# A change to a kernel

A Trainium2 kernel in raw Bass. Each change is traced through the code before it is run; then its result is given, and at the end why.

## The inputs

From the reference program:

~~~python
kernel_name = 'mk_prb_d1_jaxref_r4_a31bfd'
_drawn_inputs = setup_inputs
def setup_inputs(seed: int=0):
    np.random.seed(seed)
    _w = jnp.asarray
    def _L0_attn_setup():
        import jax, jax.numpy as jnp
        import numpy as np
        import math
        B, L, D_MODEL = (2, 512, 256)
        NUM_HEADS = 16
        FEATURE_DIM = 16
        HEAD_DIM = D_MODEL // NUM_HEADS
        EPS = 1e-12
        def taylor_exp(x):
            d = x.shape[-1]
            r2 = math.sqrt(2.0)
            rd = math.sqrt(d)
            rrd = math.sqrt(rd)
            x2 = (x[..., :, None] * x[..., None, :]).reshape(*x.shape[:-1], d * d) / r2
            ones = jnp.ones_like(x[..., :1])
            return jnp.concatenate([ones, x / rrd, x2 / rd], axis=-1)
        key = jax.random.key(seed)
        k0, k1, k2, k3, k4 = jax.random.split(key, 5)
        hidden_states = jax.random.normal(k0, (B, L, D_MODEL), dtype=jnp.float32)
        s = 1.0 / math.sqrt(D_MODEL)
        Wq = jax.random.normal(k1, (FEATURE_DIM * NUM_HEADS, D_MODEL), dtype=jnp.float32) * s
        Wk = jax.random.normal(k2, (FEATURE_DIM * NUM_HEADS, D_MODEL), dtype=jnp.float32) * s
        Wv = jax.random.normal(k3, (NUM_HEADS * HEAD_DIM, D_MODEL), dtype=jnp.float32) * s
        Wo = jax.random.normal(k4, (D_MODEL, NUM_HEADS * HEAD_DIM), dtype=jnp.float32) * s
        return {'hidden_states': hidden_states, 'Wq': Wq, 'Wk': Wk, 'Wv': Wv, 'Wo': Wo}
    _L0_attn_in = _L0_attn_setup()
    def _L0_ffn_setup():
        import jax, jax.numpy as jnp
        import numpy as np
        E = 8
        TOP_K = 2
        DIM = 256
        HID = 512
        key = jax.random.key(seed)
        k1, k2, k3, k4, k5 = jax.random.split(key, 5)
        s = 0.02
        x = jax.random.normal(k1, (2, 512, DIM), dtype=jnp.float32)
        Wg = jax.random.normal(k2, (DIM, E), dtype=jnp.float32) * s
        W1 = jax.random.normal(k3, (E, DIM, HID), dtype=jnp.float32) * s
        W2 = jax.random.normal(k4, (E, DIM, HID), dtype=jnp.float32) * s
        W3 = jax.random.normal(k5, (E, HID, DIM), dtype=jnp.float32) * s
        return {'x': x, 'Wg': Wg, 'W1': W1, 'W2': W2, 'W3': W3}
    _L0_ffn_in = _L0_ffn_setup()
    _d = {'L0_attn_hidden_states': _L0_attn_in['hidden_states'], 'L0_attn_Wq': _L0_attn_in['Wq'], 'L0_attn_Wk': _L0_attn_in['Wk'], 'L0_attn_Wv': _L0_attn_in['Wv'], 'L0_attn_Wo': _L0_attn_in['Wo'], 'L0_ffn_Wg': _L0_ffn_in['Wg'], 'L0_ffn_W1': _L0_ffn_in['W1'], 'L0_ffn_W2': _L0_ffn_in['W2'], 'L0_ffn_W3': _L0_ffn_in['W3']}
    _x0 = _d['L0_attn_hidden_states']
    _d['L0_attn_hidden_states'] = jax.random.normal(jax.random.fold_in(jax.random.key(seed), 1), (8, 512, 256), dtype=_x0.dtype)
    del _x0
    return _d
def setup_inputs(seed=0):
    import zlib
    import numpy as np
    out = dict(_drawn_inputs(seed))
    spreads = {}
    factors = {'L0_ffn_Wg': 3.884, 'L0_ffn_W1': 3.387, 'L0_ffn_W2': 3.356, 'L0_ffn_W3': 3.354}
    for name, (base, spread) in spreads.items():
        noise = np.random.default_rng([zlib.crc32(name.encode()), seed]).standard_normal(out[name].shape)
        drawn = base * np.exp(spread * noise) if base else spread * noise
        out[name] = jnp.asarray(drawn.astype(out[name].dtype))
    for name, factor in factors.items():
        out[name] = (out[name] * factor).astype(out[name].dtype)
    return out
~~~

## The kernel

This version passes the check below. Parts that the changes do not touch are left out, as marked.

~~~python
from contextlib import ExitStack
import concourse.bass as bass
from concourse import mybir
P = 128
NTOK = 4096
D = 256
NB = NTOK // P
NBATCH = 8
NE = 8
HID = 512
H = 16
NT = 2 * NB + NE - 1
NEG = -3.0e38
HA = 17
GR = 4
XW = D + NE + 8
VW = D + NE
PAIRS = 2 * NTOK // NBATCH
SPARE = 2 * NTOK
LAST = NBATCH - 1
NQ = 4 * NBATCH
UNITS = 11
W12_BY_POOL = (12, 14)
W12_WITH = {(1, 0): 0, (1, 2): 1, (2, 0): 2, (2, 2): 3, (3, 0): 4, (3, 2): 5, (4, 0): 6, (4, 2): 7, (6, 2): 8,
            (7, 2): 9, (7, 3): 10}
F32 = mybir.dt.float32
BF16 = mybir.dt.bfloat16
F32R = mybir.dt.float32r
I32 = mybir.dt.int32
U32 = mybir.dt.uint32
ALU = mybir.AluOpType
ACT = mybir.ActivationFunctionType
AX = mybir.AxisListType
PARTS = ((0, 0), (0, 1), (1, 0))
def slot_a(n):
    return [("v", 0, i) for i in range(4)] + [("C", 0, 0)] if n == 0 else []
def slot_b(n):
    b, qd = divmod(n, 4)
    steps = [("T", b, 0)] if qd == 0 else []
    if n:
        steps.append(("t", (n - 1) // 4, (n - 1) % 4))
    if qd == 0:
        steps.append(("c", b, 2))
    elif qd == 1:
        steps += [("x", b + 1, 0), ("x", b + 1, 1)] if b < LAST else []
    elif qd == 2:
        steps += [("c", b + 1, 0)] if b < LAST else []
    else:
        steps.append(("y", b, 0))
        steps += [("c", b + 1, 1)] if b < LAST else []
    return steps
def slot_c(n):
    b, qd = divmod(n, 4)
    if qd == 0:
        return ([("y", b - 1, 1)] if b else []) + [("c", b, 3)] + ([("r", 0, 0)] if b == 0 else [])
    if qd == 1:
        return ([("o", b - 1, 0)] if b else []) + ([("v", b + 1, 0), ("v", b + 1, 1)] if b < LAST else [])
    if qd == 2:
        return ([("v", b + 1, 2), ("v", b + 1, 3)] if b < LAST else [("G", 0, 0)]) + ([("o", b - 1, 1)] if b else [])
    return [("C", b + 1, 0), ("r", b + 1, 0)] if b < LAST else []
def sends_with(n):
    b, qd = divmod(n, 4)
    if b == 0:
        return (b, 4 * qd - 4, 4 * qd) if qd in (1, 2) else None
    return (b, 4 * qd, 4 * qd + 4) if qd < 2 else None
FIRST = (("x", 0, 0), ("x", 0, 1), ("c", 0, 0), ("c", 0, 1))
END = (("t", LAST, 3), ("y", LAST, 1), ("o", LAST, 0), ("o", LAST, 1))
def misc_uses():
    table, used = {}, [0, 0, 0]
    steps = list(FIRST)
    for n in range(NQ):
        steps += slot_a(n) + slot_b(n) + slot_c(n)
    for i, key in enumerate(steps + list(END)):
        used[i % 3] += 1
        table[key] = (i % 3, used[i % 3])
    return table, used
def pool_units(n):
    return sum(1 for u in W12_BY_POOL if u < n)
def build(nc, x, wqk, wv, wo, w12, w3, out):
    with ExitStack() as ctx:
        s = {}
        def signals(*names):
            for n in names:
                s[n] = ctx.enter_context(nc.semaphore(n))
        org = -(-nc.sbuf_base // 64) * 64
        room = (nc.sbuf_usable_end - org) // 32 * 8
        class Region:
            def __init__(self, lo, hi):
                self.at, self.hi = lo, hi
            def take(self, name, words, dt=F32, shape=None):
                lo, self.at = self.at, self.at + -(-words // 8) * 8
                assert self.at <= self.hi, (name, self.at, self.hi)
                n = words * 2 if dt == BF16 else words
                t = nc.alloc_sbuf_tensor_at(name, [P, n], dt, offset=org + 4 * lo)[:, :]
                if shape is None:
                    return t
                dims = "abcdef"[:len(shape)]
                return t.rearrange(f"p ({' '.join(dims)}) -> p {' '.join(dims)}", **dict(zip(dims, shape)))
        keep = Region(0, 344)
        ident = keep.take("ident", P)
        glist = keep.take("glist", 72, I32)
        texp = keep.take("texp", 72, I32)
        km = keep.take("km", 2)
        pidx = keep.take("pidx", 2, I32)
        pf = keep.take("pf", 2)
        warm = keep.take("warm", 1)
        A0 = room - 49152
        B0, D0, E0 = A0 + 8192, A0 + 16384, A0 + 32768
        W3h = Region(A0, B0).take("w3h", 8192, F32R, (NE * 4, D))
        W3l = Region(B0, D0).take("w3l", 8192, F32R, (NE * 4, D))
        W3r = Region(B0, D0).take("w3r", 8192, F32, (NE * 4, D))
        W12h = Region(D0, E0).take("w12h", 16384, F32R, (NE * 4, HID))
        W12l = Region(E0, room).take("w12l", 16384, F32R, (NE * 4, HID))
        W12r = Region(E0, room).take("w12r", 16384, F32, (NE * 4, HID))
        banks = ctx.enter_context(nc.psum_tensor("banks", [P, 8, 512], F32))
        rm = Region(344, A0)
        xg = rm.take("xg", GR * XW, F32, (GR, XW))
        xgh = rm.take("xgh", 256, F32R, (2, P))
        xgl = rm.take("xgl", 256, F32R, (2, P))
        hs = rm.take("hs", 512)
# ... lines 121 to 127 left out
        CT = rq.take("CT", 16, F32, (4, 4))
# ... lines 129 to 132 left out
        cum = rq.take("cum", 72, F32, (NE + 1, NE))
        gap = rq.take("gap", 64, F32, (NBATCH, NE))
        cb = rq.take("cb", NE)
        off = rq.take("off", NE)
        sel = rq.take("sel", 64, F32, (NBATCH, NE))
        cumt = rq.take("cumt", NE)
        gapt = rq.take("gapt", NE)
        rown = rq.take("rown", P)
        lists = rq.take("lists", P)
        def w3_hi(n, e):
            return Region(A0 + 1024 * n, A0 + 1024 * e)
        def w3_lo(n, e):
            return Region(B0 + 1024 * n, B0 + 1024 * e)
        def w12_hi(n):
            return Region(D0 + 1024 * n, D0 + 1024 * n + 1024)
        def w12_lo(n):
            return Region(E0 + 1024 * n, E0 + 1024 * n + 1024)
        Qs = [w3_hi(2 * g, 2 * g + 2).take(f"Qs{g}", 512) for g in range(2)]
        T0 = [w3_lo(2 * u, 2 * u + 2).take(f"T0{u}", 2048, F32, (4, 512)) for u in range(2)]
# ... lines 152 to 161 left out
        gt8 = rr.take("gt8", 64, F32, (NE, NE))
        step8 = rr.take("step8", 64, F32, (NBATCH, NE))
        iota = rr.take("iota", P)
        i128 = rr.take("i128", 32)
        ge8 = rr.take("ge8", 64, F32, (NE, NE))
        L = rr.take("L", 32, F32, (4, NE))
# ... lines 168 to 208 left out
        xs_d = nc.dram_tensor("xs_scr", (SPARE + P, XW), F32, kind="Internal").ap()
        xin = x.rearrange("(b i p) c -> b p i c", i=4, p=P)
        ores = out[0:NTOK, :].rearrange("(b i p) c -> b p i c", i=4, p=P)
        signals("c_ones", "c_id", "c_z", "c_cs0", "c_below", "c_one", "c_onesb", "c_trib", "c_iota", "c_ids", "c_p",
                "c_km", "c_b4", "d_z", "d_wqk", "d_wv", "d_wo", *(f"d_xc{i}" for i in range(4)),
                *(f"d_x{i}" for i in range(4)), "d_xs0", "d_xs1", *(f"d_o{i}" for i in range(4)),
                *(f"d_w{i}" for i in range(16)), *(f"d_t{i}" for i in range(NE)),
                "v_bn", "v_ag", "v_nt", "v_id", "c_pad", "v_xn", "p_x", "a_xh", "a_wa", "v_wa", "p_qk", "p_v",
                "p_s", "a_s", "g_mk", "p_av", "v_yw", "p_c", "p_ct", "p_t", "v_rd", "v_yn", "p_y", "a_yt", "p_o",
                "m0", "m1", "m2", "a_wh", "v_wl", "g_wl", "a_th", "v_tl",
                "v_rt", "v_M", "p_rk", "v_d", "a_ex", "v_slots", "v_te", "v_cw", "v_spare", "v_li", "p_gl", *(f"d_g{i}" for i in range(GR)), "p_gt", "a_gt", "v_gt", "p_h", "p_g",
                "a_si", "v_mu", "p_st", "a_st", "v_st", "p_yo", "v_yo", "d_sc")
        MISC, USED = misc_uses()
        def done(e, *key):
            m, n = MISC[key]
            e.wait_ge(s[f"m{m}"], n)
        def release(i, *key):
            i.then_inc(s[f"m{MISC[key][0]}"], 1)
        def bank(*key):
            return banks[:, 5 + MISC[key][0], :]
        def bb(ap, n=NB):
            return ap.unsqueeze(2).to_broadcast([P, n, NE])
        def be(ap, n=NB):
            return ap.unsqueeze(1).to_broadcast([P, n, NE])
        def unit(n):
            return slice(2 * n, 2 * n + 2)
        def rows(n):
            return slice(4 * n, 4 * n + 4)
        def x_landed(e, b):
            e.wait_ge(s[f"d_x{b % 4}"], 16 * (b // 4 + (b % 4 != 0)))
        def out_sent(e, b):
            e.wait_ge(s[f"d_o{b % 4}"], 32 * (b // 4 + 1))
        def sync_program(e):
# ... lines 242 to 245 left out
            e.wait_ge(s["v_spare"], 1)
            e.dma_start(xs_d[SPARE:SPARE + P, :], zero[:]).then_inc(s["d_z"], 16)
            e.dma_start(out[NTOK:NTOK + P, :], zero[:, 0:D]).then_inc(s["d_z"], 16)
            def store_out(b, h):
                done(e, "o", b, h)
                e.dma_start(ores[b][:, 2 * h:2 * h + 2, :], xa[b % 4][:, 2 * h:2 * h + 2, :]).then_inc(s[f"d_o{b % 4}"], 16)
            def load_w12(n):
                e.dma_start(W12r[:, unit(n), :], w12[:, unit(n), :]).then_inc(s[f"d_w{n}"], 16)
            def load_w3(n):
                e.dma_start(W3r[:, rows(n), :], w3[:, rows(n), :]).then_inc(s[f"d_t{n}"], 16)
            for b in range(NBATCH):
                if b == 0:
                    e.wait_ge(s["v_wa"], 3)
                if b < 4:
                    load_w12(2 * b)
                if b == LAST:
                    e.wait_ge(s["p_qk"], 4 * NBATCH)
                    load_w12(11)
                if b:
                    store_out(b - 1, 0)
                if b == LAST - 1:
                    e.wait_ge(s["p_v"], 4 * NBATCH)
                    load_w12(9)
                if b == LAST:
                    load_w12(12)
                if b:
# ... lines 272 to 274 left out
                if b:
                    out_sent(e, b - 1)
                    if b + 3 < NBATCH:
                        e.dma_start(xa[(b + 3) % 4][:], xin[b + 3]).then_inc(s[f"d_x{(b + 3) % 4}"], 16)
                if b == 5:
                    load_w12(8)
                elif b == 6:
                    load_w12(10)
            e.wait_ge(s["p_av"], NQ - 1)
            load_w3(0)
            load_w3(1)
            load_w12(13)
            e.wait_ge(s["p_av"], NQ)
            load_w3(2)
            store_out(LAST, 0)
            store_out(LAST, 1)
            load_w3(3)
            e.wait_ge(s["a_th"], 2)
            load_w3(4)
            e.wait_ge(s["p_t"], NQ)
            load_w3(5)
            e.wait_ge(s["a_th"], 3)
            done(e, "G", 0, 0)
            e.wait_ge(s["v_te"], 1)
            load_w3(6)
            e.wait_ge(s["p_o"], 2 * NBATCH)
            load_w12(14)
            e.wait_ge(s["a_th"], 4)
            load_w3(7)
            out_sent(e, LAST)
            load_w12(15)
        def gpsimd_program(e):
# ... lines 307 to 326 left out
            def mask(n):
                for v, sq in ((T0[n % 2][:, :, 0:P], 2), (T1[:, :, 0:P], 4), (T1[:, :, 384:512], 4), (T2[:, :, 0:P], 5)):
                    e.wait_ge(s["a_s"], 5 * n + sq)
                    e.affine_select(out=v, in_=v, pattern=[[0, 4], [1, P]], compare_op=ALU.is_ge, fill=-1.0, base=0,
                                    channel_multiplier=-1).then_inc(s["g_mk"], 1)
            def send(b, i0, i1):
                e.wait_ge(s["v_xn"], b + 1)
                e.wait_ge(s["v_id"], b + 1)
                e.wait_ge(s["v_slots"], b + 1)
                e.wait_ge(s["v_cw"], b + 1)
                for i in range(i0, i1):
                    k, blk = divmod(i, 4)
                    e.indirect_dma_start(xs_d, bass.IndirectOffsetOnAxis(slots[:, k, 4 * b + blk:4 * b + blk + 1].bitcast(U32), 0),
                                         xb[b % 2][:, blk, :], None).then_inc(s[f"d_xs{b % 2}"], 16)
            for n in range(NQ):
                mask(n)
                if sends_with(n):
                    send(*sends_with(n))
            def gather(t):
                if t >= GR:
                    e.wait_ge(s["d_sc"], 16 * (t - GR + 1))
                    e.wait_ge(s["p_gt"], t - GR + 1)
                e.indirect_dma_start(xg[:, t % GR, :], None, xs_d,
                                     bass.IndirectOffsetOnAxis(glist[:, t:t + 1].bitcast(U32), 0)).then_inc(s[f"d_g{t % GR}"], 16)
            def scatter(t):
                e.wait_ge(s["v_yo"], t + 1)
                if t == 0:
                    for b in range(4, NBATCH):
                        out_sent(e, b)
                    e.wait_ge(s["d_z"], 32)
                else:
                    e.wait_ge(s["d_sc"], 16 * t)
                e.indirect_dma_start(out, bass.IndirectOffsetOnAxis(xg[:, t % GR, D + NE:D + NE + 1].bitcast(U32), 0), yo[:, t % 2, :], None,
                                     compute_op=ALU.add).then_inc(s["d_sc"], 16)
            def w12_low(n):
                e.wait_ge(s["a_wh"], n + 1)
                e.tensor_tensor(W12l[:, unit(n), :], W12r[:, unit(n), :], W12h[:, unit(n), :].bitcast(F32),
                                ALU.subtract).then_inc(s["g_wl"], 1)
            done(e, "G", 0, 0)
            e.wait_ge(s["p_s"], 5 * NQ)
            e.wait_ge(s["d_xs0"], 512)
            e.wait_ge(s["d_xs1"], 512)
            e.wait_ge(s["d_z"], 32)
            for t in range(GR):
                gather(t)
            for t in range(NT):
                if t and t + GR <= NT:
                    gather(t + GR - 1)
                if UNITS + t in W12_BY_POOL:
                    w12_low(UNITS + t)
                scatter(t)
            e.wait_ge(s["d_sc"], 16 * NT)
        def scalar_program(e):
# ... lines 380 to 382 left out
            def squares0(n):
                for h in range(2):
                    e.wait_ge(s["p_s"], 5 * n + h + 1)
                    if n >= 2 and h == 0:
                        e.wait_ge(s["p_av"], n - 1)
                    e.activation(T0[n % 2][:, 2 * h:2 * h + 2, :], banks[:, 2 * h:2 * h + 2, :], ACT.Square, scale=0.25,
                                 bias=1.0).then_inc(s["a_s"], 1)
            def squares1(n):
                for h in range(2):
                    e.wait_ge(s["p_s"], 5 * n + h + 3)
                    if n and h == 0:
                        e.wait_ge(s["p_av"], n)
                    e.activation(T1[:, 2 * h:2 * h + 2, :], banks[:, 2 * h:2 * h + 2, :], ACT.Square, scale=0.25,
                                 bias=1.0).then_inc(s["a_s"], 1)
            def squares2(n):
                e.wait_ge(s["p_s"], 5 * n + 5)
                e.activation(T2[:], banks[:, 0:4, 0:256], ACT.Square, scale=0.25, bias=1.0).then_inc(s["a_s"], 1)
            def step(kind, b, k):
                if kind == "x":
                    e.wait_ge(s["p_x"], 2 * b + k + 1)
                    if b:
                        e.wait_ge(s["p_qk"], 4 * b)
                    e.activation(xTh[:, k, :], bank("x", b, k), ACT.Copy).then_inc(s["a_xh"], 1)
                elif kind == "c" and k % 2 == 0:
                    e.wait_ge(s["p_qk"], 4 * b + k + 1)
                    release(e.activation(Qs[k // 2][:], bank("c", b, k), ACT.Copy), "c", b, k)
                elif kind == "C":
                    e.wait_ge(s["p_c"], b + 1)
                    if b:
                        e.wait_ge(s["p_ct"], b)
                    else:
                        e.wait_ge(s["c_cs0"], 1)
                    release(e.activation(Cs[:, :, 0:HA], bank("C", b, 0)[:, 0:4 * HA].rearrange("p (r c) -> p r c", r=4),
                                         ACT.Copy), "C", b, 0)
                elif kind == "y":
                    e.wait_ge(s["p_y"], 2 * b + k + 1)
                    if b:
                        e.wait_ge(s["p_o"], 2 * b)
                    e.activation(yTh[:, k, :], bank("y", b, k), ACT.Copy).then_inc(s["a_yt"], 1)
            def exponent(b):
                e.wait_ge(s["v_d"], b + 1)
                e.activation(gx[:, 0, :], gx[:, 0, :], ACT.Exp).then_inc(s["a_ex"], 1)
            def w12_high(n):
                e.wait_ge(s[f"d_w{n}"], 16)
                e.activation(W12h[:, unit(n), :], W12r[:, unit(n), :], ACT.Copy).then_inc(s["a_wh"], 1)
            def w3_high(n):
                e.wait_ge(s[f"d_t{n}"], 16)
                e.activation(W3h[:, rows(n), :], W3r[:, rows(n), :], ACT.Copy).then_inc(s["a_th"], 1)
            e.wait_ge(s["d_wqk"], 16)
            e.activation(Wqh[:], wqk_r[:], ACT.Copy).then_inc(s["a_wa"], 1)
            e.wait_ge(s["d_wv"], 16)
            e.activation(Wvh[:], wv_r[:], ACT.Copy).then_inc(s["a_wa"], 1)
            for item in FIRST:
                step(*item)
            e.wait_ge(s["d_wo"], 16)
            e.activation(Woh[:], wo_r[:], ACT.Copy).then_inc(s["a_wa"], 1)
            for n in range(NQ):
                b, qd = divmod(n, 4)
                squares0(n)
                for item in slot_a(n):
                    step(*item)
                if (b, qd) in W12_WITH:
                    u = W12_WITH[b, qd]
                    if u == 8:
                        e.wait_ge(s["p_x"], 2 * NBATCH - 2)
                        e.wait_ge(s["d_xs0"], 512)
                    elif u == 9:
                        e.wait_ge(s["p_x"], 2 * NBATCH)
                        e.wait_ge(s["d_xs1"], 512)
                    elif u == 10:
                        e.wait_ge(s["p_v"], 4 * NBATCH)
                        e.wait_ge(s["d_z"], 32)
                    w12_high(u)
                squares1(n)
                for item in slot_b(n):
                    step(*item)
                squares2(n)
                if n == 0:
                    exponent(0)
                elif qd == 3 and b < LAST:
                    exponent(b + 1)
                for item in slot_c(n):
                    step(*item)
            def expert_x(t):
                e.wait_ge(s["p_gt"], t + 1)
                if t:
                    e.wait_ge(s["p_g"], t)
                e.activation(xgh[:], banks[:, 4, 0:256].rearrange("p (k n) -> p k n", k=2), ACT.Copy).then_inc(s["a_gt"], 1)
            def high_s(t):
                e.wait_ge(s["p_st"], t + 1)
                if t:
                    e.wait_ge(s["p_yo"], t)
                e.activation(sTh[:], banks[:, 5, :], ACT.Copy).then_inc(s["a_st"], 1)
            e.activation(warm[:, 0:1], pf[:, 0:1], ACT.Silu)
            expert_x(0)
            w3_high(0)
            step("y", LAST, 1)
            for t in range(NT + 1):
                if t >= 1:
                    high_s(t - 1)
                if t < NT:
                    e.wait_ge(s["p_h"], t + 1)
                    e.activation(hs[:], banks[:, 2 * (t % 2), :], ACT.Silu).then_inc(s["a_si"], 1)
                if t + 1 < NT:
                    expert_x(t + 1)
                if t + 1 < NE:
                    if t == 0:
                        e.wait_ge(s["p_av"], NQ)
                    w3_high(t + 1)
                if UNITS + t < 16:
                    if t == 2:
                        e.wait_ge(s["p_y"], 2 * NBATCH)
                    elif t == 3:
                        e.wait_ge(s["p_o"], 2 * NBATCH)
                    w12_high(UNITS + t)
        def vector_program(e):
            count = {"v_rt": 0, "v_M": 0, "v_d": 0, "v_slots": 0, "v_te": 0, "v_cw": 0, "v_spare": 0,
                     "v_li": 0, "v_nt": 0}
            def then(instruction, name="v_rt"):
                count[name] += 1
                instruction.then_inc(s[name], 1)
                e.wait_ge(s[name], count[name])
            def stats(b):
                u = b % 2
                if b:
                    x_landed(e, b)
                for t in range(4):
                    if b == 0:
                        e.wait_ge(s[f"d_xc{t}"], 16)
                    e.bn_stats(st6[:, u, t, :], xa[b % 4][:, t, :]).then_inc(s["v_bn"], 1)
                e.wait_ge(s["v_bn"], 4 * b + 4)
                for t in range(4):
                    e.bn_aggr(mv[:, u, t, :], st6[:, u, t, :]).then_inc(s["v_ag"], 1)
                e.wait_ge(s["v_ag"], 4 * b + 4)
            def rsqrt(b):
                u = b % 2
                v, r, a = sm[:, u, 0, :], sm[:, u, 1, :], sm[:, u, 2, :]
                then(e.tensor_scalar(v, mv[:, u, :, 1], 1e-5, None, ALU.add), "v_nt")
                then(e.tensor_scalar(a.bitcast(I32), v.bitcast(I32), 1, None, ALU.logical_shift_right), "v_nt")
                then(e.tensor_scalar(r.bitcast(I32), a.bitcast(I32), -1.0, float(0x5F3759DF), ALU.mult, ALU.add), "v_nt")
                for _ in range(3):
                    then(e.scalar_tensor_tensor(a, v, -0.5, r, ALU.mult, ALU.mult), "v_nt")
                    then(e.tensor_tensor(a, a, r, ALU.mult), "v_nt")
                    then(e.scalar_tensor_tensor(r, a, 1.5, r, ALU.add, ALU.mult), "v_nt")
            def norm_x(b):
                u = b % 2
                if b >= 2:
                    e.wait_ge(s["p_x"], 2 * (b - 2) + 2)
                    e.wait_ge(s[f"d_xs{u}"], 128 * (b // 2))
                for t in range(4):
                    i = e.tensor_scalar(xb[u][:, t, 0:D], xa[b % 4][:, t, :], mv[:, u, t, 0:1], sm[:, u, 1, t:t + 1],
                                        ALU.subtract, ALU.mult)
                i.then_inc(s["v_xn"], 1)
            def ids(b):
                e.tensor_copy(xb[b % 2][:, :, D + NE].bitcast(I32), ids_i[:, 4 * b:4 * b + 4]).then_inc(s["v_id"], 1)
            def w_low(n, lo, raw, hi):
                e.wait_ge(s["a_wa"], n)
                e.tensor_tensor(lo[:], raw[:], hi[:].bitcast(F32), ALU.subtract).then_inc(s["v_wa"], 1)
            def w12_low(n):
                e.wait_ge(s["a_wh"], n + 1)
                e.tensor_tensor(W12l[:, unit(n), :], W12r[:, unit(n), :], W12h[:, unit(n), :].bitcast(F32),
                                ALU.subtract).then_inc(s["v_wl"], 1)
            def w3_low(n):
                e.wait_ge(s["a_th"], n + 1)
                e.tensor_tensor(W3l[:, rows(n), :], W3r[:, rows(n), :], W3h[:, rows(n), :].bitcast(F32),
                                ALU.subtract).then_inc(s["v_tl"], 1)
            def copy_yw(n):
                e.wait_ge(s["p_av"], n + 1)
                if n >= 2:
                    e.wait_ge(s["p_t"], n - 1)
                done(e, "T", n // 4, 0)
                e.tensor_tensor(yw[:, n % 2, :].rearrange("p (i m) -> p i m", i=4), banks[:, 4, :].rearrange("p (i m) -> p i m", i=4),
                                CT[:, n % 4, :].unsqueeze(2).to_broadcast([P, 4, P]), ALU.add).then_inc(s["v_yw"], 1)
            def normalise(b, qd):
# ... lines 557 to 559 left out
                e.wait_ge(s["p_t"], n + 1)
                e.tensor_scalar(rd[:, u], y4[:, :, :, 16], 2e-12, None, ALU.add).then_inc(s["v_rd"], 1)
                e.wait_ge(s["v_rd"], 2 * n + 1)
                e.reciprocal(rd[:, u], rd[:, u]).then_inc(s["v_rd"], 1)
# ... lines 564 to 569 left out
            def step(kind, b, k):
                if kind == "x":
                    e.wait_ge(s["a_xh"], 2 * b + k + 1)
                    release(e.tensor_tensor(xTl[:, k, :], bank("x", b, k), xTh[:, k, :].bitcast(F32), ALU.subtract), "x", b, k)
                elif kind == "c" and k % 2:
                    e.wait_ge(s["p_qk"], 4 * b + k + 1)
                    if k == 1 and b:
                        e.wait_ge(s["p_s"], 5 * (4 * b - 2))
                    elif k == 3 and b:
                        e.wait_ge(s["p_s"], 5 * (4 * b))
                    e.wait_ge(s["c_km"], 1)
                    for h in range(2):
                        i = e.tensor_scalar(Ks[:, k // 2, h, :], bank("c", b, k), km[:, h:h + 1], None, ALU.mult)
                    release(i, "c", b, k)
                elif kind == "v":
                    e.wait_ge(s["p_v"], 4 * b + k + 1)
                    e.wait_ge(s["c_one"], 2)
                    if b >= 2:
                        e.wait_ge(s["p_av"], 4 * (b - 1))
                    e.tensor_copy(L[:, k, :], bank("v", b, k)[:, D:VW]).then_inc(s["v_rt"], 1)
                    count["v_rt"] += 1
                    i = e.tensor_copy(vau[b % 2][:, k, :, 0:16], bank("v", b, k)[:, 0:D].rearrange("p (h c) -> p h c", c=16))
                    release(i, "v", b, k)
                elif kind == "T":
                    e.wait_ge(s["p_ct"], b + 1)
                    if b:
                        e.wait_ge(s["v_yw"], 4 * b)
                    i = e.tensor_copy(CT[:], bank("T", b, 0)[:, 0:P].rearrange("p (q i) -> p q i", q=4)[:, :, 0:4])
                    release(i, "T", b, 0)
                elif kind == "t":
                    normalise(b, k)
                elif kind == "r":
                    places(b)
                elif kind == "G":
                    e.wait_ge(s["p_gl"], 1)
                    release(e.tensor_copy(glist[:], bank("G", 0, 0)[:, 0:72]), "G", 0, 0)
                elif kind == "y":
                    e.wait_ge(s["a_yt"], 2 * b + k + 1)
                    release(e.tensor_tensor(yTl[:, k, :], bank("y", b, k), yTh[:, k, :].bitcast(F32), ALU.subtract), "y", b, k)
                elif kind == "o":
                    e.wait_ge(s["p_o"], 2 * b + k + 1)
                    xr = xa[b % 4][:, 2 * k:2 * k + 2, :]
                    release(e.tensor_tensor(xr, bank("o", b, k).rearrange("p (i c) -> p i c", i=2), xr, ALU.add), "o", b, k)
            def top(b, k):
                e.wait_ge(s["v_rt"], count["v_rt"])
                then(e.tensor_reduce(m12[:, k], L[:], AX.X, ALU.max))
                then(e.tensor_tensor(eq[:], L[:], bb(m12[:, k], 4), ALU.is_equal))
                then(e.tensor_tensor(eq[:], eq[:], be(i8m[:], 4), ALU.mult))
                then(e.tensor_reduce(ix[:], eq[:], AX.X, ALU.min))
                then(e.tensor_tensor(oh[:, k], be(i8m[:], 4), bb(ix[:], 4), ALU.is_equal))
                if k == 0:
                    then(e.scalar_tensor_tensor(L[:], oh[:, 0], NEG, L[:], ALU.mult, ALU.add))
                    return
                if b:
                    e.wait_ge(s["p_rk"], b)
                then(e.tensor_tensor(Mb[:].rearrange("p (b e) -> p b e", e=NE), oh[:, 0], oh[:, 1], ALU.add), "v_M")
                then(e.tensor_tensor(gx[:, 0, :], m12[:, 1], m12[:, 0], ALU.subtract), "v_d")
            def gates(b):
                w = xb[b % 2][:, :, D:D + NE]
                e.wait_ge(s["a_ex"], b + 1)
                then(e.tensor_scalar(gx[:, 1, :], gx[:, 0, :], 1.0, None, ALU.add))
                then(e.reciprocal(gx[:, 1, :], gx[:, 1, :]))
                then(e.tensor_tensor(gx[:, 2, :], gx[:, 0, :], gx[:, 1, :], ALU.mult))
                then(e.tensor_tensor(w, oh[:, 0], bb(gx[:, 1, :], 4), ALU.mult))
                then(e.tensor_tensor(eq[:], oh[:, 1], bb(gx[:, 2, :], 4), ALU.mult))
                then(e.tensor_tensor(w, w, eq[:], ALU.add), "v_cw")
            def places(b):
# ... lines 637 to 645 left out
                for k in range(2):
                    then(e.tensor_tensor(eq[:], oh[:, k], rk[:], ALU.mult))
                    then(e.tensor_reduce(sf[:, k, :], eq[:], AX.X, ALU.add))
                then(e.tensor_scalar(slots[:, :, 4 * b:4 * b + 4], sf[:], float(PAIRS * b), None, ALU.add), "v_slots")
            def tiles():
                then(e.tensor_tensor(c32[:], cum[:, NBATCH, :].unsqueeze(2).to_broadcast([P, NE, 32]),
                                     i128[:].unsqueeze(1).to_broadcast([P, NE, 32]), ALU.is_gt))
                then(e.tensor_reduce(tl[:], c32[:], AX.X, ALU.add))
                then(e.tensor_scalar(tl[:], tl[:], 1.0, None, ALU.max))
                then(e.tensor_tensor(ge8[:], ge8[:], be(tl[:], NE), ALU.mult))
                then(e.tensor_reduce(end[:], ge8[:], AX.X, ALU.add))
                then(e.tensor_tensor(tl[:], end[:], tl[:], ALU.subtract))
            def rows_of_tiles():
                then(e.tensor_scalar(rk[:, 0, :], end[:], pf[:, 0:1], None, ALU.is_le))
                then(e.tensor_reduce(of[:, 0:1], rk[:, 0, :], AX.X, ALU.add))
                then(e.tensor_scalar(of[:, 0:1], of[:, 0:1], 7.0, None, ALU.min))
                then(e.tensor_scalar(rk[:, 1, :], i8, of[:, 0:1], None, ALU.is_equal))
                then(e.tensor_tensor(rk[:, 2, :], rk[:, 1, :], tl[:], ALU.mult))
                then(e.tensor_reduce(of[:, 1:2], rk[:, 2, :], AX.X, ALU.add))
                then(e.tensor_scalar(of[:, 1:2], of[:, 1:2], -128.0, pf[:, 1:2], ALU.mult, ALU.add))
                then(e.tensor_scalar(rown[:], iota[:], of[:, 1:2], None, ALU.add))
                then(e.tensor_tensor(sel[:], cum[:, 1:NE + 1, :], be(rk[:, 1, :], NE), ALU.mult))
                then(e.tensor_reduce(cumt[:], sel[:], AX.X, ALU.add))
                then(e.tensor_copy(step8[:, 0:1, :], gap[:, 0:1, :]))
                then(e.tensor_tensor(step8[:, 1:NE, :], gap[:, 1:NE, :], gap[:, 0:NE - 1, :], ALU.subtract))
            def rows_by_batch():
                then(e.tensor_tensor(sel[:], step8[:], be(rk[:, 1, :], NE), ALU.mult))
                then(e.tensor_reduce(gapt[:], sel[:], AX.X, ALU.add))
                then(e.tensor_scalar(lists[:], rown[:], gapt[:, 0:1], None, ALU.add))
                for b in range(1, NBATCH):
                    then(e.tensor_scalar(part[:], rown[:], cumt[:, b - 1:b], gapt[:, b:b + 1], ALU.is_ge, ALU.mult))
                    then(e.tensor_tensor(lists[:], lists[:], part[:], ALU.add))
                then(e.tensor_tensor(lists[:], lists[:], dummy[:], ALU.subtract))
                then(e.scalar_tensor_tensor(lists[:], rown[:], cumt[:, NE - 1:NE], lists[:], ALU.is_lt, ALU.mult))
                then(e.tensor_tensor(lists[:], lists[:], dummy[:], ALU.add), "v_li")
            def experts():
                then(e.tensor_tensor(cmp[:], iota[:, 0:72].unsqueeze(2).to_broadcast([P, 72, 7]),
                                     end[:, 0:7].unsqueeze(1).to_broadcast([P, 72, 7]), ALU.is_ge))
                then(e.tensor_reduce(tf[:], cmp[:], AX.X, ALU.add))
                then(e.tensor_copy(texp[:], tf[:]), "v_te")
            e.memset(banks[:, 4, :], 0.0).then_inc(s["c_b4"], 1)
            stats(0)
            rsqrt(0)
            norm_x(0)
            e.wait_ge(s["c_p"], 1)
            then(e.tensor_scalar(pidx[:, 1:2], pidx[:, 0:1], 4, 1, ALU.logical_shift_right, ALU.bitwise_and))
            then(e.tensor_copy(km[:, 1:2], pidx[:, 1:2]))
            then(e.tensor_copy(pf[:, 0:1], pidx[:, 0:1]))
            then(e.tensor_scalar(pf[:, 1:2], pf[:, 0:1], 128.0, None, ALU.mult))
            e.tensor_scalar(km[:, 0:1], km[:, 1:2], -1.0, 1.0, ALU.mult, ALU.add).then_inc(s["c_km"], 1)
            w_low(1, Wql, wqk_r, Wqh)
            w_low(2, Wvl, wv_r, Wvh)
            for item in FIRST:
                step(*item)
            stats(1)
            w_low(3, Wol, wo_r, Woh)
            rsqrt(1)
            norm_x(1)
            e.wait_ge(s["c_iota"], 1)
            then(e.tensor_copy(iota[:], iota_i[:]))
            then(e.tensor_scalar(dummy[:], iota[:], float(SPARE), None, ALU.add))
            then(e.memset(cum[:, 0, :], 0.0))
            then(e.tensor_tensor(gt8[:], bb(i8, NE), be(i8, NE), ALU.is_gt))
            e.wait_ge(s["c_z"], 1)
            then(e.tensor_scalar(zero[:, D + NE:D + NE + 1].bitcast(I32), pf[:, 0:1], float(NTOK), None, ALU.add), "v_spare")
            e.wait_ge(s["c_ids"], 1)
            e.wait_ge(s["c_pad"], 2)
            ids(0)
            ids(1)
            then(e.tensor_scalar(i8m[:], i8, -8.0, None, ALU.add))
            then(e.tensor_scalar(i128[:], iota[:, 0:32], 128.0, None, ALU.mult))
            then(e.tensor_tensor(ge8[:], bb(i8, NE), be(i8, NE), ALU.is_ge))
            for n in range(NQ):
                b, qd = divmod(n, 4)
                if n:
                    copy_yw(n - 1)
                if n == 1:
                    gates(0)
                elif b and qd == 0:
                    gates(b)
                for item in slot_a(n):
                    step(*item)
                if n == 0:
                    top(0, 0)
                    top(0, 1)
                elif qd == 3 and b < LAST:
                    top(b + 1, 1)
                for item in slot_b(n) + slot_c(n):
                    step(*item)
                if b < NBATCH - 2:
                    if qd == 1:
                        stats(b + 2)
                    elif qd == 3:
                        rsqrt(b + 2)
                        norm_x(b + 2)
                        ids(b + 2)
                if qd == 2 and b < LAST:
                    top(b + 1, 0)
                if (b, qd) in W12_WITH:
                    w12_low(W12_WITH[b, qd])
                if n == NQ - 5:
                    tiles()
                elif n == NQ - 4:
                    rows_of_tiles()
                    rows_by_batch()
                elif n == NQ - 3:
                    experts()
            copy_yw(NQ - 1)
            step("t", LAST, 3)
            def expert_x(t):
                e.wait_ge(s["a_gt"], t + 1)
                e.tensor_tensor(xgl[:], banks[:, 4, 0:256].rearrange("p (k n) -> p k n", k=2), xgh[:].bitcast(F32),
                                ALU.subtract).then_inc(s["v_gt"], 1)
            def low_s(t):
                e.wait_ge(s["a_st"], t + 1)
                e.tensor_tensor(sTl[:], banks[:, 5, :], sTh[:].bitcast(F32), ALU.subtract).then_inc(s["v_st"], 1)
            def weigh_y(t):
                expert = e.value_load(texp[0:1, t:t + 1], min_val=0, max_val=NE - 1)
                e.wait_ge(s["p_yo"], t + 1)
                if t >= 2:
                    e.wait_ge(s["d_sc"], 16 * (t - 1))
                e.tensor_scalar(yo[:, t % 2, :], banks[:, 6 + t % 2, 0:256], xg[:, t % GR, bass.ds(expert + D, 1)], None,
                                ALU.mult).then_inc(s["v_yo"], 1)
            expert_x(0)
            step("y", LAST, 1)
            step("o", LAST, 0)
            w3_low(0)
            for t in range(NT + 1):
                if t >= 1:
                    low_s(t - 1)
                if t < NT:
                    e.wait_ge(s["a_si"], t + 1)
                    e.wait_ge(s["p_g"], t + 1)
                    e.tensor_tensor(hs[:], banks[:, 2 * (t % 2) + 1, :], hs[:], ALU.mult).then_inc(s["v_mu"], 1)
                if t == 0:
                    step("o", LAST, 1)
                if t + 1 < NT:
                    expert_x(t + 1)
                if t + 1 < NE:
                    w3_low(t + 1)
                if UNITS + t < 16 and UNITS + t not in W12_BY_POOL:
                    w12_low(UNITS + t)
                if t >= 1:
                    weigh_y(t - 1)
        def tensor_program(e):
            def scores(n, part):
                b, qd = divmod(n, 4)
                g, h = divmod(qd, 2)
                if part == 0 and h == 0:
                    done(e, "c", b, 2 * g)
                    done(e, "c", b, 2 * g + 1)
                jobs = (((0, 0, 512, 0),), ((1, 0, 384, 128), (3, 384, 128, 384)), ((2, 0, 256, 256),))[part]
                for j, (jm, c0, w, q0) in enumerate(jobs):
                    for r in range(4):
                        if j == 0:
                            if part == 0 and n and r == 0:
                                e.wait_ge(s["a_s"], 5 * n)
                            elif part and r % 2 == 0:
                                e.wait_ge(s["a_s"], 5 * n + 2 * (part - 1) + r // 2 + 1)
                        rr = slice(32 * r, 32 * r + 32)
                        i = e.matmul(banks[:, r, c0:c0 + w], Ks[rr, g, h, jm * P:(jm + 1) * P], Qs[g][rr, q0:q0 + w],
                                     start=True, stop=True)
                        if j == len(jobs) - 1 and (r == 3 or (r == 1 and part < 2)):
                            i.then_inc(s["p_s"], 1)
            def attend(n):
# ... lines 811 to 814 left out
                if n:
                    e.wait_ge(s["v_yw"], n)
                else:
                    e.wait_ge(s["c_b4"], 1)
                for jm, w, v, mk in ((0, 512, T0[n % 2], 1), (1, 384, T1[:, :, 0:384], 2), (3, 128, T1[:, :, 384:512], 3),
# ... lines 820 to 825 left out
            def step(kind, b, k):
# ... lines 827 to 834 left out
                elif kind == "c":
# ... lines 836 to 838 left out
                    for j in range(2):
                        for q, (ai, wi) in enumerate(PARTS):
                            i = e.matmul(o, (Wqh, Wql)[wi][:, j, k * P:(k + 1) * P], (xTh, xTl)[ai][:, j, :],
                                         start=(j == 0 and q == 0), stop=(j == 1 and q == 2))
                    i.then_inc(s["p_qk"], 1)
                elif kind == "v":
# ... lines 845 to 847 left out
                    for j in range(2):
                        for q, (ai, wi) in enumerate(PARTS):
                            i = e.matmul(o[:, 0:VW], (xTh, xTl)[ai][:, j, k * P:(k + 1) * P], (Wvh, Wvl)[wi][:, j, :],
                                         start=(j == 0 and q == 0), stop=(j == 1 and q == 2))
                    i.then_inc(s["p_v"], 1)
                elif kind == "C":
                    for j in range(4):
# ... lines 855 to 877 left out
                elif kind == "o":
# ... lines 879 to 881 left out
                    for t in range(2):
                        for j in range(2):
                            for q, (ai, wi) in enumerate(PARTS):
                                i = e.matmul(o[:, t * D:(t + 1) * D], (yTh, yTl)[ai][:, j, (2 * k + t) * P:(2 * k + t + 1) * P],
                                             (Woh, Wol)[wi][:, j, :], start=(j == 0 and q == 0), stop=(j == 1 and q == 2))
                    i.then_inc(s["p_o"], 1)
                elif kind == "r":
# ... lines 889 to 898 left out
            def free(key):
                m, n = MISC[key]
                if n > 1:
                    e.wait_ge(s[f"m{m}"], n - 1)
            for item in FIRST:
                step(*item)
            for n in range(NQ):
                scores(n, 0)
                if n:
# ... lines 908 to 914 left out
                for item in slot_c(n):
                    step(*item)
            attend(NQ - 1)
            step("t", LAST, 3)
            def transpose_g(t):
                e.wait_ge(s[f"d_g{t % GR}"], 16 * (t // GR + 1))
                if t:
                    e.wait_ge(s["v_gt"], t)
                for k in range(2):
                    i = e.transpose(banks[:, 4, k * P:(k + 1) * P], xg[:, t % GR, k * P:(k + 1) * P], ident[:])
                i.then_inc(s["p_gt"], 1)
            expert = {}
            def up(t, m):
                e.wait_ge(s["v_gt"], t + 1)
                if t >= 2:
                    e.wait_ge(s["a_si" if m == 0 else "v_mu"], t - 1)
                for k in range(2):
                    for n, (a, w) in enumerate(((xgh, W12h), (xgh, W12l), (xgl, W12h))):
                        i = e.matmul(banks[:, 2 * (t % 2) + m, :], a[:, k, :], w[:, bass.ds(expert[t] * 4 + (2 * k + m), 1), :],
                                     start=(k == 0 and n == 0), stop=(k == 1 and n == 2))
                i.then_inc(s["p_h" if m == 0 else "p_g"], 1)
            def transpose_s(t):
                e.wait_ge(s["v_mu"], t + 1)
                if t:
                    e.wait_ge(s["v_st"], t)
                for k in range(4):
                    i = e.transpose(banks[:, 5, k * P:(k + 1) * P], hs[:, k * P:(k + 1) * P], ident[:])
                i.then_inc(s["p_st"], 1)
            def down(t):
                for n, (a, w) in enumerate(((sTh, W3h), (sTh, W3l), (sTl, W3h))):
                    if n == 0:
                        e.wait_ge(s["a_st"], t + 1)
                        if t >= 2:
                            e.wait_ge(s["v_yo"], t - 1)
                    if n == 2:
                        e.wait_ge(s["v_st"], t + 1)
                    for k in range(4):
                        i = e.matmul(banks[:, 6 + t % 2, 0:256], a[:, k * P:(k + 1) * P], w[:, bass.ds(expert[t] * 4 + k, 1), :],
                                     start=(k == 0 and n == 0), stop=(k == 3 and n == 2))
                i.then_inc(s["p_yo"], 1)
            def expert_of(t):
                expert[t] = e.value_load(texp[0:1, t:t + 1], min_val=0, max_val=NE - 1)
                if t < NE:
                    e.wait_ge(s["v_wl"], 2 * t + 2 - pool_units(2 * t + 2))
                    if pool_units(2 * t + 2):
                        e.wait_ge(s["g_wl"], pool_units(2 * t + 2))
            e.wait_ge(s["v_yw"], NQ)
            transpose_g(0)
            step("y", LAST, 1)
            e.wait_ge(s["v_te"], 1)
            e.wait_ge(s["a_s"], 5 * NQ)
            expert_of(0)
            up(0, 0)
            step("o", LAST, 0)
            up(0, 1)
            step("o", LAST, 1)
            transpose_g(1)
            for m in range(3):
# ... lines 973 to 991 left out
def kernel(L0_attn_hidden_states, L0_attn_Wq, L0_attn_Wk, L0_attn_Wv, L0_attn_Wo,
# ... lines 993 to 996 left out
    def rows(a):
        a = np.asarray(a)
        return a.reshape(2, P, a.shape[1]).transpose(1, 0, 2)
    def stacked(w):
        return w.reshape(D, 2, 2, 4, 16).transpose(0, 1, 3, 2, 4).reshape(D, 2, P)
    wq, wk, wv, wo = (np.asarray(w).T for w in (L0_attn_Wq, L0_attn_Wk, L0_attn_Wv, L0_attn_Wo))
    wqk = np.stack([stacked(wq), stacked(wk)], axis=2).reshape(D, 512)
# ... lines 1004 to 1014 left out
    args = [nc.dram_tensor(k, v.shape, mybir.dt.from_np(v.dtype), kind="ExternalInput").ap()
            for k, v in arrays.items()]
    args.append(nc.dram_tensor("out", (NTOK + P, D), F32, kind="ExternalOutput").ap())
    build(nc, *args)
    r = run_bass_kernel_spmd(nc, [arrays], core_ids=[0])
    return r.results[0]["out"][:NTOK].reshape(8, 512, D)
~~~

## The check

Each version is built for the chip and then run in the instruction-level simulator with its race detector on. The run must end, and the outputs must be finite and agree with the reference within bounds. A version can fail by a data race, a semaphore race, a deadlock, NaN or inf, wrong values, a read of memory that it has not written, or a refusal by the build. The simulator fills memory that was never written with NaN and refuses most reads of bytes that still belong to an earlier tile.

## Change 1, to the kernel above

~~~diff
--- before.py
+++ after.py
@@ -19,10 +19,10 @@
 SPARE = 2 * NTOK
 LAST = NBATCH - 1
 NQ = 4 * NBATCH
-UNITS = 11
+UNITS = 10
 W12_BY_POOL = (12, 14)
 W12_WITH = {(1, 0): 0, (1, 2): 1, (2, 0): 2, (2, 2): 3, (3, 0): 4, (3, 2): 5, (4, 0): 6, (4, 2): 7, (6, 2): 8,
-            (7, 2): 9, (7, 3): 10}
+            (7, 3): 9}
 F32 = mybir.dt.float32
 BF16 = mybir.dt.bfloat16
 F32R = mybir.dt.float32r
@@ -52,17 +52,15 @@
 def slot_c(n):
     b, qd = divmod(n, 4)
     if qd == 0:
-        return ([("y", b - 1, 1)] if b else []) + [("c", b, 3)] + ([("r", 0, 0)] if b == 0 else [])
+        return ([("y", b - 1, 1)] if b else []) + [("c", b, 3), ("r", b, 0)]
     if qd == 1:
         return ([("o", b - 1, 0)] if b else []) + ([("v", b + 1, 0), ("v", b + 1, 1)] if b < LAST else [])
     if qd == 2:
-        return ([("v", b + 1, 2), ("v", b + 1, 3)] if b < LAST else [("G", 0, 0)]) + ([("o", b - 1, 1)] if b else [])
-    return [("C", b + 1, 0), ("r", b + 1, 0)] if b < LAST else []
+        return ([("v", b + 1, 2), ("v", b + 1, 3)] if b < LAST else []) + ([("o", b - 1, 1)] if b else [])
+    return [("C", b + 1, 0)] if b < LAST else [("G", 0, 0)]
 def sends_with(n):
     b, qd = divmod(n, 4)
-    if b == 0:
-        return (b, 4 * qd - 4, 4 * qd) if qd in (1, 2) else None
-    return (b, 4 * qd, 4 * qd + 4) if qd < 2 else None
+    return (b, 4 * qd - 4, 4 * qd) if qd in (1, 2) else None
 FIRST = (("x", 0, 0), ("x", 0, 1), ("c", 0, 0), ("c", 0, 1))
 END = (("t", LAST, 3), ("y", LAST, 1), ("o", LAST, 0), ("o", LAST, 1))
 def misc_uses():
@@ -449,18 +447,13 @@
                     elif u == 9:
                         e.wait_ge(s["p_x"], 2 * NBATCH)
                         e.wait_ge(s["d_xs1"], 512)
-                    elif u == 10:
-                        e.wait_ge(s["p_v"], 4 * NBATCH)
-                        e.wait_ge(s["d_z"], 32)
                     w12_high(u)
                 squares1(n)
                 for item in slot_b(n):
                     step(*item)
                 squares2(n)
-                if n == 0:
-                    exponent(0)
-                elif qd == 3 and b < LAST:
-                    exponent(b + 1)
+                if qd == 0:
+                    exponent(b)
                 for item in slot_c(n):
                     step(*item)
             def expert_x(t):
@@ -719,36 +712,32 @@
                 b, qd = divmod(n, 4)
                 if n:
                     copy_yw(n - 1)
-                if n == 1:
-                    gates(0)
-                elif b and qd == 0:
-                    gates(b)
                 for item in slot_a(n):
                     step(*item)
                 if n == 0:
                     top(0, 0)
                     top(0, 1)
-                elif qd == 3 and b < LAST:
-                    top(b + 1, 1)
                 for item in slot_b(n) + slot_c(n):
                     step(*item)
+                if qd == 0:
+                    gates(b)
                 if b < NBATCH - 2:
                     if qd == 1:
                         stats(b + 2)
+                        rsqrt(b + 2)
                     elif qd == 3:
-                        rsqrt(b + 2)
                         norm_x(b + 2)
                         ids(b + 2)
-                if qd == 2 and b < LAST:
-                    top(b + 1, 0)
+                if qd >= 2 and b < LAST:
+                    top(b + 1, qd - 2)
                 if (b, qd) in W12_WITH:
                     w12_low(W12_WITH[b, qd])
-                if n == NQ - 5:
+                if n == NQ - 4:
                     tiles()
-                elif n == NQ - 4:
+                elif n == NQ - 3:
                     rows_of_tiles()
                     rows_by_batch()
-                elif n == NQ - 3:
+                elif n == NQ - 2:
                     experts()
             copy_yw(NQ - 1)
             step("t", LAST, 3)
~~~

### Trace

1. The hunks in order.
 - `UNITS` goes 11 to 10, and `W12_WITH` loses `(7, 2): 9` and `(7, 3): 10` and gains `(7, 3): 9`. This touches W12h/W12l units 9 to 15 and semaphores a_wh, v_wl, g_wl.
 - `slot_c`: `("r", b, 0)` moves from quarter 3 of batch b-1 to quarter 0 of batch b, and G moves from n=30 to n=31. This touches the rotating banks 5 to 7 and m0 to m2.
 - `sends_with`: for b ≥ 1 the sends move from quarters 0 and 1 to quarters 1 and 2. This touches xb, xs_d, d_xs0, d_xs1.
 - Scalar: the `u == 10` waits (p_v, d_z) go, and `exponent(b)` runs at quarter 0 (v_d, a_ex).
 - Vector: `gates(b)` goes after the steps, `top(b+1, 1)` goes to the end of quarter 3, `rsqrt` moves to quarter 1, and tiles/rows/experts run one n later.

2. Unit counts. In the loop, units 0 to 9 go high on ScalarE and low on VectorE. In the tail, `UNITS + t < 16` gives 10 to 15 for t = 0 to 5. VectorE takes 10, 11, 13, 15 and the pool takes 12 at t=2 and 14 at t=4. The v_wl total is 10 + 4 = 14. `expert_of(7)` waits for 16 - 2 = 14 and for g_wl 2; `expert_of(6)` waits for 13 and 1. The counts agree.

3. Does unit 10 lose protection with its p_v and d_z waits? It is now written in the tail at t=0, after `expert_x(0)` waits `p_gt` ≥ 1. That signal comes from `transpose_g(0)`, which waits d_g0. The pool issues that gather only after `e.wait_ge(s["d_z"], 32)`. TensorE matmuls complete in program order, so p_gt also covers the last `p_v`. The chain replaces both waits. The p_y wait at t=2 and the p_o wait at t=3 still precede units 13 and 14, now at t=3 and t=4.

4. Routing order, middle trip b=3. `top(3, 0)` runs at n=10 after the four `v` steps of n=9 and n=10, and `top(3, 1)` runs at n=11. The v_d signal is then present for `exponent(3)` at n=12. ScalarE runs it after squares2(12) and before slot_c. VectorE reaches places(3) in slot_c, then `gates(3)` waits a_ex 4. Before that, its `("y", 2, 1)` step needs a_yt, which ScalarE produces after the exponent. No cycle is visible there. The inside of places is partly left out.
 `top(4, 0)`, which overwrites `oh[:, 0]`, comes at n=14, after gates(3) has read it.

5. Last trips: places(7) and gates(7) at n=28, then tiles() at n=28 after them, rows at n=29, experts at n=30, G at n=31. `cum` is therefore used after its last batch. The tensor half of G is left out, but v_li is set two quarters before VectorE's G step. The `load_w3(6)` waits on G and v_te stand unchanged.

6. `norm_x(b + 2)` at quarter 3 waits `d_xs` ≥ 128 * ((b+2) // 2). For b=2, `norm_x(4)` at n=11 needs 256 on d_xs0, that is, batches 0 and 2 complete. Batch 2 is now sent at n=9 and n=10, each after that quarter's mask. Those masks need ScalarE only through n=10, and ScalarE does not need norm_x(4) for that. This wait closes by `send(*sends_with(n))` at n=10.

7. Another reader of d_xs0 is the ScalarE loop. At (6, 2), n=26, u is 8: `e.wait_ge(s["p_x"], 2 * NBATCH - 2)`, then `e.wait_ge(s["d_xs0"], 512)`. This sits between `squares0(n)` and `squares1(n)`. Which sends make up 512? Each even batch has 8 sends of 16, or 128; batches 0, 2, 4 and 6 give exactly 512. So every send of batch 6 has to land.

8. When does batch 6 go out now? `return (b, 4 * qd - 4, 4 * qd) if qd in (1, 2) else None` gives n=25: rows 0 to 3, and n=26: rows 4 to 7. After n=25 d_xs0 stands at 384 + 64 = 448. The missing 64 are issued by `send` at n=26.

9. Can the pool reach that send? Its loop is `mask(n)` first, then the send. `mask(26)` waits `a_s` at 5 * 26 + 2 = 132, then 134, 134 and 135. ScalarE raises a_s by 2 in squares0, 2 in squares1 and 1 in squares2. After squares0(26) the value is 132.
 The first mask passes. The second waits for 134, which needs squares1(26).
 squares1(26) stands behind the wait d_xs0 ≥ 512 in ScalarE's own stream. That wait needs the send, which stands behind mask(26). ScalarE waits on the pool and the pool waits on ScalarE.

10. Could another source break the cycle? The a_s increments printed are only in the three squares functions, all on ScalarE. The d_xs increments come only from `send` among the printed lines; part of gpsimd_program is left out, but the final `e.wait_ge(s["d_xs0"], 512)` matches the 32 sends exactly. Before the diff, batch 6 left at n=24 and n=25, so the count was complete without mask(26); the `(6, 2): 8` entry was not moved along. The Trainium skill's architecture overview says that each engine has its own instruction stream and that engines synchronize only through semaphores, so nothing else can release either side.

11. The same test for unit 9 at (7, 3), n=31: d_xs1 512 needs batch 7's sends at n=29 and n=30, and mask(30) needs only ScalarE through squares2(30). That one closes; the move of unit 9 from (7, 2) to (7, 3) matches the later send, while unit 8 has no such move.

12. Ranking. The cycle of steps 7 to 9 does not depend on timing: at n=26 the count is at most 448 on every schedule. No earlier quarter has a ScalarE wait on d_xs. The places traced before n=26 show no race or wrong value. The forecast is a hang in quarter 26, with ScalarE at d_xs0 ≥ 512 and the pool at a_s ≥ 134.

Verdict before the run: it deadlocks (chance of passing: 3 in 100).

### Result

The version deadlocked.

~~~text
DeadlockException: Deadlock detected!
simulate(): machine quiescent with 21 timeline(s) still parked — deadlock:
  Core 0: ACT waits for PL, PL waits for ACT.
  Core 0: ACT is stuck at I-2230 (EventSemaphore, just before kernel.py:425): d_xs0 (Sem125) is 448 and must be >= 512. PL I-906 (DMACopy, kernel.py:337) would add 16, but comes 9 instructions after I-891, where PL is stuck; 3 more instructions would add to it.
  Core 0: PL is stuck at I-891 (RegisterMove, just before kernel.py:328): a_s (Sem168) is 132 and must be >= 134. ACT I-2234 (Activation, kernel.py:393) would add 1, but comes 3 instructions after I-2230, where ACT is stuck; 27 more instructions would add to it.
  Core 0: DVE is stuck at I-4356 (EventSemaphore, just before kernel.py:582): p_v (Sem166) is 30 and must be >= 31. PE I-8929 (Matmult, kernel.py:839) would add 1, but comes 11 instructions after I-8915, where PE is stuck; 1 more instruction would add to it.
  Core 0: PE is stuck at I-8915 (Matmult, kernel.py:795): a_s (Sem168) is 132 and must be >= 133. ACT I-2234 (Activation, kernel.py:393) would add 1, but comes 3 instructions after I-2230, where ACT is stuck; 27 more instructions would add to it.
  Core 0: SP is stuck at I-200 (DMACopy, kern
~~~

## Trying a fix

Steps 7 to 9 found it: ACT waits for `d_xs0` at 512 while it is 448, before squares1(26), and PL waits for `a_s` at 134 while it is 132, in mask(26). Unit 8 must move behind batch 6's later send, as unit 9 did.

~~~diff
--- before.py
+++ after.py
@@ -22,5 +22,5 @@
 UNITS = 10
 W12_BY_POOL = (12, 14)
-W12_WITH = {(1, 0): 0, (1, 2): 1, (2, 0): 2, (2, 2): 3, (3, 0): 4, (3, 2): 5, (4, 0): 6, (4, 2): 7, (6, 2): 8,
+W12_WITH = {(1, 0): 0, (1, 2): 1, (2, 0): 2, (2, 2): 3, (3, 0): 4, (3, 2): 5, (4, 0): 6, (4, 2): 7, (6, 3): 8,
             (7, 3): 9}
 F32 = mybir.dt.float32
~~~

At n=27 the wait for 512 needs only mask(26) and its send, and ScalarE has then passed squares2(26). Both engines read `W12_WITH`, so the high and low halves of unit 8 move together and a_wh and v_wl keep their order and totals. No space changes. The remaining risk is a hidden fault in the later routing at n=28 to 31, where left-out overlays may meet the weight loads; a pass is more likely than not. Chance of passing: 77 in 100.

The patched version passed the check.

The run confirms that moving unit 8 to n=27 closes the cycle, and no fault showed in the later routing; the patched version was not run on a chip. The patch cures the fault and gives up only unit 8's conversion in n=26. The forecast's "needs only mask(26) and its send" is too narrow: `send` also waits for v_xn, v_id, v_slots and v_cw at 7, which VectorE raises by n=24. No other printed place needs mending.

## Why change 1 failed

The rule comes from the code: a wait must not precede, in its own stream, the increment that its release needs. In the passing kernel the same wait was safe, because batch 6 was sent at n=24 and n=25, before `mask(26)`. A chip would hang too (not run), as the Trainium skill lets engines synchronize only through semaphores.

The trace in hindsight. The forecast was right, and steps 7 to 9 decided it and hold. Step 10 rested partly on left-out lines of `gpsimd_program`, and step 5 on the left-out tensor half of G. The patched version keeps the moved `sends_with`, routing order and tail units, so the simulator met no fault in what steps 3 to 6 and 11 closed; that settles nothing about a chip. The trace named no second fault.

To carry over. When a change delays the sends that raise a semaphore, recount for every wait on that semaphore what has been sent by then, and check that the remaining sends do not need a later increment from the waiting engine itself.
